# A change to a kernel

A Trainium2 kernel in raw Bass. Each change is traced through the code before it is run; then its result is given, and at the end why.

## The inputs

From the reference program:

~~~python
kernel_name = 'mk_seq_preln_d1_jaxref_r8_8eafc3'
~~~

The reference program's inputs, by name, type and shape:

~~~text
L0_attn_x: float32 [8, 512, 128]
L0_attn_in_proj_w: float32 [256, 128]
L0_attn_conv_w: float32 [128, 8]
L0_attn_conv_b: float32 [128]
L0_attn_x_proj_w: float32 [40, 128]
L0_attn_dt_proj_w: float32 [128, 8]
L0_attn_dt_proj_b: float32 [128]
L0_attn_A_log: float32 [128, 16]
L0_attn_D_param: float32 [128]
L0_attn_out_proj_w: float32 [128, 128]
L0_attn_ln1_g: float32 [128]
L0_attn_ln1_b: float32 [128]
L0_attn_ln2_g: float32 [128]
L0_attn_ln2_b: float32 [128]
L0_attn_w1: float32 [512, 128]
L0_attn_b1: float32 [512]
L0_attn_w2: float32 [128, 512]
L0_attn_b2: float32 [128]
L0_ffn_router_w: float32 [128, 8]
L0_ffn_w1: float32 [8, 128, 256]
L0_ffn_w2: float32 [8, 256, 128]
~~~

## The kernel

This version passes the check below. Parts that the changes do not touch are left out, as marked.

~~~python
import concourse.bass as bass
from concourse import mybir
from contextlib import ExitStack
FP32 = mybir.dt.float32
FP32R = mybir.dt.float32r
BF16 = mybir.dt.bfloat16
ALU = mybir.AluOpType
ACT = mybir.ActivationFunctionType
AX = mybir.AxisListType
NB, T, D = 8, 512, 128
P = 128
NT = T // P
NS = 16
KC = 8
HF = 4
NE, FE = 8, 2
EPS_LN, EPS_TOP = 1e-5, 1e-9
BCP = 96
V_CONVB, V_DTB, V_D, V_G1, V_B1, V_G2, V_B2, V_FB, V_ALOG = 0, 1, 2, 3, 4, 5, 6, 7, 11
NV = V_ALOG + NS
R_DBX, R_H, R_HC = 2, 4, 8
FIRST_ROUND, FULL_FROM, FULL_TO, ROUNDS = -2, 4, NB - 2, NB + 3
NORMS, FRONT, SCAN, MIDDLE, EXPERT, TAIL = range(6)
def stages(i):
    out = []
    for b in (i + 2, i + 1, i, i - 1, i - 2, i - 3):
        if isinstance(b, int) and not 0 <= b < NB:
            b = None
        out.append(b)
    return out
def rounds(engine, body):
    for i in range(FIRST_ROUND, FULL_FROM):
        body(i)
    with engine.Fori(FULL_FROM, FULL_TO) as i:
        body(i)
    for i in range(FULL_TO, ROUNDS):
        body(i)
def mamba_moe(nc, x, vecs, in_wT, conv_rows, xbc_wT, xdt_w, dt_wT, out_wT, w1T, w2T, b2, router_w,
              moe_w1, moe_w2, identity, select, tie_limit, out):
    ctx = ExitStack()
    with ctx:
        def sb(name, shape, dt=FP32):
            return ctx.enter_context(nc.sbuf_tensor(name, shape, dt))
        def sem(name):
            return ctx.enter_context(nc.semaphore(name))
        vec = sb("vec", [P, NV])
        inw = sb("inw", [P, 2 * D])
        convw = [sb(f"convw{k}", [P, KC, D], FP32R) for k in range(2)]
        zw = [sb(f"zw{k}", [P, D], FP32R) for k in range(2)]
# ... lines 50 to 60 left out
        m2w = sb("m2w", [P, NE, FE, D])
        ident = sb("ident", [P, P])
        sel = sb("sel", [BCP, 2 * NS], BF16)
        tie = sb("tie", [P, NE * NE])
        expA = sb("expA", [P, NS])
        negA = sb("negA", [P, NS])
        neghalf = sb("neghalf", [P, NT])
        xs = sb("xs", [P, NB * T])
        xa = sb("xa", [P, 4 * T])
        xc = sb("xc", [P, 2 * T])
        zs = sb("zs", [P, 2 * T])
        delta = sb("delta", [P, 2 * T])
        u = sb("u", [P, 2 * T])
        bc = sb("bc", [BCP, 2 * T], BF16)
        cw = sb("cw", [P, NB * NT * NE])
        stat = [sb(f"stat{k}", [P, NT, 6]) for k in range(4)]
        mv = [sb(f"mv{k}", [P, NT, 2]) for k in range(4)]
        vare = [sb(f"vare{k}", [P, NT]) for k in range(4)]
        rstd = [sb(f"rstd{k}", [P, NT]) for k in range(4)]
        xn1 = sb("xn1", [P, T])
        xnT = [sb(f"xnT{k}", [P, KC - 1 + T], FP32R) for k in range(2)]
        resid = sb("resid", [BCP, T])
        midp = sb("midp", [BCP, T], BF16)
        reld = sb("reld", [P, T])
        expd = sb("expd", [P, T])
        lnd = sb("lnd", [P, T])
# ... lines 87 to 93 left out
        x1 = sb("x1", [P, T])
        xn2 = sb("xn2", [P, T])
# ... lines 96 to 111 left out
        convf = hm[:, 0:KC * D // T, :].rearrange("p a (k e) -> p (a k) e", e=D)
        m1w = hid[:, :, :].rearrange("p k (e f) -> p (k e) f", f=FE * P)
        def bank(name):
            return ctx.enter_context(nc.psum_tensor(name, [P, T], FP32))
# ... lines 116 to 118 left out
        pO = bank("pO")
        w_loaded, x0_loaded, xr_loaded, wb_loaded = sem("w_loaded"), sem("x0_loaded"), sem("xr_loaded"), sem("wb_loaded")
        consts_set, expA_done, negA_done, convw_done = sem("consts_set"), sem("expA_done"), sem("negA_done"), sem("convw_done")
        deltaw_mm, deltaw_done = sem("deltaw_mm"), sem("deltaw_done")
        stats_done = [sem(f"stats_done{k}") for k in range(4)]
        mv_done = [sem(f"mv_done{k}") for k in range(4)]
        vare_done = [sem(f"vare_done{k}") for k in range(4)]
        rstd_done = [sem(f"rstd_done{k}") for k in range(4)]
        norm_done = [sem(f"norm_done{k}") for k in range(4)]
        t1_mm, xnfull_done, xnhi_done, xnlo_done, conv_mm, xc_done = (
            sem("t1_mm"), sem("xnfull_done"), sem("xnhi_done"), sem("xnlo_done"), sem("conv_mm"), sem("xc_done"))
        convf_done, zw_split = sem("convf_done"), sem("zw_split")
        z_mm, zs_done, bc_mm, bchi_done = sem("z_mm"), sem("zs_done"), sem("bc_mm"), sem("bchi_done")
        resid_done, midp_done, bc_done = sem("resid_done"), sem("midp_done"), sem("bc_done")
        delta_mm, delta_read, expd_done, lnd_done = sem("delta_mm"), sem("delta_read"), sem("expd_done"), sem("lnd_done")
# ... lines 134 to 139 left out
        yg_done, out_mm, x1_done, xb_done, xx_done = sem("yg_done"), sem("out_mm"), sem("x1_done"), sem("xb_done"), sem("xx_done")
        t2_mm, x2T_done, hid_mm, hid_done, ffn_mm, res_done = (
            sem("t2_mm"), sem("x2T_done"), sem("hid_mm"), sem("hid_done"), sem("ffn_mm"), sem("res_done"))
        t3_mm, x3hi_done, x3T_done = sem("t3_mm"), sem("x3hi_done"), sem("x3T_done")
# ... lines 144 to 150 left out
        def of(t, b, n=T):
            places = t.shape[1] // n
            return t[:, bass.ds((b if places == NB else b % places) * n, n)]
        def tok(ap, j):
            return ap[:, j * D:(j + 1) * D]
        def apart(engine):
            engine.sem_inc(parted[engine.engine], 1)
        def B_bank(n):
            return pBC[2 * n % 3 if n < NS - 1 else 2]
        def C_bank(n):
            return pBC[(2 * n + 1) % 3 if n != NS - 2 else 0]
        def state_at(st, m):
            return (st[SCAN], m) if m < NS else (st[FRONT], m - NS)
        def slot_in(st, busy, idle):
            return busy if st[SCAN] is not None else idle
        FRONT_LOADS = 9
        BACK_LOADS = 7
# ... lines 168 to 172 left out
        def _(sp):
            sp.dma_start(xs4[:, 0], xv[:, 0]).then_inc(x0_loaded, 16)
            sp.dma_start(vec[:, :], vecs).then_inc(w_loaded, 16)
            sp.dma_start(ident[:, :], identity).then_inc(w_loaded, 16)
            sp.dma_start(inw[:, :], in_wT).then_inc(w_loaded, 16)
            sp.dma_start(convb, conv_rows.unsqueeze(0).broadcast_to([P, KC, D])).then_inc(w_loaded, 16)
            sp.dma_start(xbcw[:, :], xbc_wT).then_inc(w_loaded, 16)
            sp.dma_start(xdtw[:, :], xdt_w).then_inc(w_loaded, 16)
            sp.dma_start(dtw[:, :], dt_wT).then_inc(w_loaded, 16)
            sp.dma_start(sel[:, :], select).then_inc(w_loaded, 16)
            sp.dma_start(tie[:, :], tie_limit).then_inc(w_loaded, 16)
            sp.dma_start(xs4[:, 1:NB], xv[:, 1:NB]).then_inc(xr_loaded, 16)
            sp.dma_start(outw[:, :], out_wT).then_inc(wb_loaded, 16)
            sp.dma_start(f1w[:, :], w1T).then_inc(wb_loaded, 16)
            sp.dma_start(f2w[:, :, :], w2T).then_inc(wb_loaded, 16)
            sp.dma_start(b2all[:, :], b2.broadcast_to([P, D])).then_inc(wb_loaded, 16)
            sp.dma_start(rw[:, :], router_w).then_inc(wb_loaded, 16)
            sp.dma_start(m1w, moe_w1).then_inc(wb_loaded, 16)
            sp.dma_start(m2w[:, :, :, :], moe_w2).then_inc(wb_loaded, 16)
            with sp.Fori(0, NB) as b:
                sp.wait_ge(acc_done, b * NE + NE)
                sp.dma_start(ov[:, bass.ds(b, 1)], xs4[:, bass.ds(b, 1)]).then_inc(stored, 16)
            sp.wait_ge(stored, 16 * NB)
        HIDDEN_AT = [2, 4, 6, 8, 10, 12, 14, 16]
        SILU_AT = [3, 5, 7, 9, 11, 13, 15, 17]
        OUT_AT = [5, 7, 9, 11, 13, 15, 17, 19]
        WEIGH_AT = [6, 8, 10, 12, 14, 16, 18, 20]
        CONV_AT = (14, 14, 14, 15, 15, 16, 16, 16)
        FFN_AT = (12, 12, 13, 13)
        BANK = dict(t1=0, conv=0, bc=0, delta=0, z=0, h3=0, t3=1, router=1, out=1, t2=1, h0=1, h1=1, h2=1, ffn=1)
        def z_bank(st):
            return slot_in(st, BANK["z"], 1 - BANK["z"])
        def experts_at(slots, n, st):
            for e, slot in enumerate(slots):
                if slot < NS and slot == n and st[EXPERT] is not None:
                    yield st[EXPERT], e
                if slot >= NS and slot - NS == n and st[TAIL] is not None:
                    yield st[TAIL], e
        @block.tensor
        def _(pe):
# ... lines 213 to 220 left out
            def bank_of(st, k):
                return z_bank(st) if turns[k][0] == "z" else turns[k][3]
            def wait_bank(i, k):
                for back in range(1, 2 * len(turns)):
                    j = k - back
                    r = i if j >= 0 else i - 1
                    if isinstance(r, int) and r < FIRST_ROUND:
                        return
                    _, _, stage, _, read, per, nth = turns[j % len(turns)]
                    b = stages(r)[stage]
                    if bank_of(stages(r), j % len(turns)) == bank_of(stages(i), k) and b is not None:
                        pe.wait_ge(read, b * per + nth)
                        return
            def transpose4(dst, src, done):
                for j in range(NT):
                    last = nc.tensor.transpose(tok(dst, j), tok(src, j), ident[:, :])
                last.then_inc(done, 1)
# ... lines 238 to 301 left out
            def broadcast(row, bank, b, done):
                nc.tensor.matmul(bank[:, :], sel[:, row:row + 1].broadcast_to([BCP, P]), of(bc, b), start=True, stop=True).then_inc(done, 1)
            def broadcast_B(b, n):
                later = not isinstance(b, int) or b >= 1
# ... lines 306 to 317 left out
            def broadcast_C(b, n):
                if n == 0:
                    if not isinstance(b, int) or b >= 1:
                        pe.wait_ge(cs_done, b * NS)
                elif n == NS - 2:
                    pe.wait_ge(cs_done, b * NS + n)
                else:
                    pe.wait_ge(dBx_done, b * NS + n)
                broadcast(NS + n, C_bank(n), b, C_mm)
            def expert_hidden(b, e):
                if e == 0:
                    pe.wait_ge(x3T_done, b + 1)
                    if isinstance(b, int) and b == 0:
                        pe.wait_ge(m1w_split, 2)
                for f in range(FE):
                    if not isinstance(b, int) or b * NE + e >= 1:
                        pe.wait_ge(silu_done, b * NE * FE + e * FE + f - 1)
                    for k, (w, a) in enumerate(((0, 0), (1, 0), (0, 1))):
                        last = nc.tensor.matmul(pH[f][:, :], m1wp[w][:, e, f * P:(f + 1) * P], x3T[a][:, :],
                                                start=(k == 0), stop=(k == 2))
                    last.then_inc(ehid_mm, 1)
            def expert_out(b, e):
                pe.wait_ge(silu_done, b * NE * FE + e * FE + 2)
                if not isinstance(b, int) or b * NE + e >= 1:
                    pe.wait_ge(ym_done, b * NE + e)
                for j in range(NT):
                    for f in range(FE):
                        last = nc.tensor.matmul(tok(pO, j), hm[:, (e % 2) * FE + f, j * P:(j + 1) * P], m2w[:, e, f, :],
                                                start=(f == 0), stop=(f == FE - 1))
                last.then_inc(eout_mm, 1)
            def experts(st, n):
                for b, e in experts_at(HIDDEN_AT, n, st):
                    expert_hidden(b, e)
                for b, e in experts_at(OUT_AT, n, st):
                    expert_out(b, e)
            def body(i):
                st = stages(i)
                if isinstance(i, int) and i == 1:
                    pe.wait_ge(wb_loaded, 16 * BACK_LOADS)
                for n in range(NS):
                    b, m = state_at(st, n + 1)
                    if b is not None:
                        broadcast_C(b, m)
                    b, m = state_at(st, n + 2)
                    if b is not None:
                        broadcast_B(b, m)
                    if st[SCAN] is None and n == 2:
                        experts(st, n)
                    for k, (name, slots, stage, *_) in enumerate(turns):
                        for part, slot in enumerate(slots):
                            b = st[stage] if slot < NS else st[stage + 1]
                            if slot % NS == n and b is not None:
                                if part == 0:
                                    wait_bank(i, k)
                                product(st, name, b, part)
                    if not (st[SCAN] is None and n == 2):
                        experts(st, n)
            rounds(pe, body)
        @block.scalar
        def _(act):
            act.wait_ge(w_loaded, 16 * FRONT_LOADS)
            nc.scalar.activation(expA[:, :], vec[:, V_ALOG:V_ALOG + NS], ACT.Exp).then_inc(expA_done, 1)
            act.wait_ge(deltaw_mm, 1)
            nc.scalar.activation(deltaw[:, :], pG[0][:, 0:D], ACT.Copy).then_inc(deltaw_done, 1)
            DECAYS_AFTER = {13: (16, 17, 18)}
            def decays_before(i):
                if isinstance(i, int) and i == NB - 2:
                    return {4: (12, 13), 5: (14, 15), 14: (19, 20, 21), 15: (22, 23)}
                if isinstance(i, int) and i == NB - 1:
                    return {4: (8, 9, 10), 5: (11, 12), 10: (13, 14, 15)}
                return {4: (12, 13), 5: (14, 15), 14: (19, 20, 21, 22, 23), 15: (24, 25, 26, 27)}
            def decay(b, n):
                if n == 0:
                    act.wait_ge(delta_done, b + 1)
                    if isinstance(b, int) and b == 0:
                        act.wait_ge(negA_done, 1)
                if not isinstance(b, int) or b >= 1:
                    act.wait_ge(scan_done, (b - 1) * NS + n + 1)
                apart(act)
                nc.scalar.activation(dA[:, n, :], of(delta, b), ACT.Exp,
                                     scale=negA[:, n:n + 1]).then_inc(dA_done, 1)
            def body(i):
                st = stages(i)
                norms, front, middle, expert = st[NORMS], st[FRONT], st[MIDDLE], st[EXPERT]
                for n in range(NS):
                    b, m = state_at(st, n + 1)
                    if b is not None:
                        act.wait_ge(C_mm, b * NS + m + 1)
                        if not isinstance(b, int) or NS * b + m >= R_H:
                            act.wait_ge(hC_done, b * NS + m - R_H + 1)
                        nc.scalar.activation(cs[:, m % R_H, :], C_bank(m)[:, :], ACT.Copy).then_inc(cs_done, 1)
                    if norms is not None and n == 12:
                        act.wait_ge(t1_mm, norms + 1)
                        nc.scalar.activation(xn1[:, :], pG[BANK["t1"]][:, :], ACT.Identity,
                                             scale=vec[:, V_G1:V_G1 + 1], bias=vec[:, V_B1:V_B1 + 1]).then_inc(xnfull_done, 1)
                        if isinstance(norms, int) and norms == 0:
                            act.wait_ge(consts_set, 1)
                        else:
                            act.wait_ge(z_mm, norms)
                            act.wait_ge(conv_mm, norms)
                        act.wait_ge(xnfull_done, norms + 1)
                        nc.scalar.activation(xnT[0][:, KC - 1:], xn1[:, :], ACT.Copy).then_inc(xnhi_done, 1)
                    if expert is not None and n == 1:
                        act.wait_ge(t3_mm, expert + 1)
                        if not isinstance(expert, int) or expert >= 1:
                            act.wait_ge(ehid_mm, expert * NE * FE)
                        nc.scalar.activation(x3T[0][:, :], pG[BANK["t3"]][:, :], ACT.Copy).then_inc(x3hi_done, 1)
                    if front is not None and n == 2:
# ... lines 426 to 432 left out
                        nc.scalar.activation(of(xc, front), pG[BANK["conv"]][:, :], ACT.Silu,
                                             bias=vec[:, V_CONVB:V_CONVB + 1]).then_inc(xc_done, 1)
                    if front is not None and n == slot_in(st, 6, 8):
                        act.wait_ge(z_mm, front + 1)
# ... lines 437 to 444 left out
                    if front is not None and n == 3:
                        bias = vec[:, V_DTB:V_DTB + 1]
                        act.wait_ge(delta_mm, front + 1)
                        nc.scalar.activation(expd[:, :], pG[BANK["delta"]][:, :], ACT.Abs, bias=bias)
                        nc.scalar.activation(reld[:, :], pG[BANK["delta"]][:, :], ACT.Relu, bias=bias).then_inc(delta_read, 1)
                    if middle is not None and n == 6:
                        act.wait_ge(t2_mm, middle + 1)
                        nc.scalar.activation(x2T[:, :], pG[BANK["t2"]][:, :], ACT.Identity, scale=vec[:, V_G2:V_G2 + 1],
                                             bias=vec[:, V_B2:V_B2 + 1]).then_inc(x2T_done, 1)
                    if front is not None and n == 4:
                        act.wait_ge(delta_read, front + 1)
                        nc.scalar.activation(expd[:, :], expd[:, :], ACT.Exp, scale=-1.0).then_inc(expd_done, 1)
                    if front is not None and n == slot_in(st, 8, 4):
                        act.wait_ge(expd_done, front + 1)
                        nc.scalar.activation(lnd[:, :], expd[:, :], ACT.Ln, bias=1.0).then_inc(lnd_done, 1)
                    if expert is not None and n == 5:
                        act.wait_ge(rlog_done, expert + 1)
                        nc.scalar.activation(rexp[:, :, :], rlog[:, :, :], ACT.Exp).then_inc(rexp_done, 1)
                    for m in decays_before(i).get(n, ()):
                        b, m = state_at(st, m)
                        if b is not None:
                            decay(b, m)
                    for b, e in experts_at(SILU_AT, n, st):
                        for f in range(FE):
                            act.wait_ge(ehid_mm, b * NE * FE + e * FE + f + 1)
# ... lines 470 to 472 left out
                    if middle is not None and 7 <= n < 7 + HF:
# ... lines 474 to 477 left out
                        nc.scalar.activation(hid[:, k, :], pG[BANK[f"h{k}"]][:, :], ACT.Relu,
                                             bias=vec[:, V_FB + k:V_FB + k + 1]).then_inc(hid_done, 1)
                    if front is not None and n == 10:
                        act.wait_ge(resid_done, front + 1)
                        nc.scalar.activation(midp[64:96, :], resid[64:96, :], ACT.Copy).then_inc(midp_done, 1)
                        apart(act)
                        nc.scalar.activation(bc[32:64, bass.ds(front % 2 * T, T)], resid[32:64, :], ACT.Copy).then_inc(bc_done, 1)
                    for m in DECAYS_AFTER.get(n, ()):
                        b, m = state_at(st, m)
                        if b is not None:
                            decay(b, m)
            rounds(act, body)
        @block.vector
        def _(dve):
            for part in xnT:
                nc.vector.memset(part[:, 0:KC - 1].bitcast(FP32), 0.0)
            nc.vector.memset(neghalf[:, :], -0.5).then_inc(consts_set, 1)
            def split(parts, whole, done):
                nc.vector.tensor_copy(parts[0], whole).then_inc(done, 1)
                dve.wait_ge(done, 1)
                nc.vector.tensor_tensor(parts[1], whole, parts[0].bitcast(FP32), ALU.subtract).then_inc(done, 1)
            def statistics(k, b, src):
                apart(dve)
                for j in range(NT):
                    last = nc.vector.bn_stats(stat[k][:, j, :], tok(src, j))
                last.then_inc(stats_done[k], 1)
            def gather(k, b):
                dve.wait_ge(stats_done[k], b + 1)
                apart(dve)
                for j in range(NT):
                    last = nc.vector.bn_aggr(mv[k][:, j, :], stat[k][:, j, :])
                last.then_inc(mv_done[k], 1)
            def normalise(k, b, dst, src):
                dve.wait_ge(rstd_done[k], b + 1)
                apart(dve)
                for j in range(NT):
                    last = nc.vector.tensor_scalar(tok(dst, j), tok(src, j), mv[k][:, j, 0:1], rstd[k][:, j:j + 1],
                                                   ALU.subtract, ALU.mult)
                last.then_inc(norm_done[k], 1)
            def drive(b, n):
                if n == 0:
                    dve.wait_ge(u_done, b + 1)
                dve.wait_ge(B_mm, b * NS + n + 1)
                if not isinstance(b, int) or NS * b + n >= R_DBX:
                    dve.wait_ge(scan_done, b * NS + n - R_DBX + 1)
                nc.vector.tensor_tensor(dBx[:, n % R_DBX, :], of(u, b), B_bank(n)[:, :], ALU.mult).then_inc(dBx_done, 1)
            SUM_AT = (7, 11, 13)
            def sum_pairs(b, q):
                a = 4 * q % R_HC
                dve.wait_ge(hC_done, b * NS + 4 * q + 4)
                if not isinstance(b, int) or 4 * b + q >= 1:
                    dve.wait_ge(ysum_done, 4 * b + q)
                nc.vector.tensor_tensor(quad[:, :, :], hC[:, a:a + 2, :], hC[:, a + 2:a + 4, :], ALU.add).then_inc(quad_done, 1)
            def sum_quad(b, q):
                dve.wait_ge(quad_done, 4 * b + q + 1)
                nc.vector.tensor_tensor(quad[:, 0, :], quad[:, 0, :], quad[:, 1, :], ALU.add).then_inc(quarter_done, 1)
            def sum_total(b, q):
                dve.wait_ge(quarter_done, 4 * b + q + 1)
                if q == 0:
                    if not isinstance(b, int) or b >= 1:
                        dve.wait_ge(out_mm, b)
                    nc.vector.scalar_tensor_tensor(out=ysum[:, :], in0=of(xc, b), scalar=vec[:, V_D:V_D + 1],
                                                   in1=quad[:, 0, :], op0=ALU.mult, op1=ALU.add).then_inc(ysum_done, 1)
                else:
                    nc.vector.tensor_tensor(ysum[:, :], ysum[:, :], quad[:, 0, :],
                                            ALU.add).then_inc(ysum_done, 1)
            def router_head(b):
                dve.wait_ge(router_mm, b + 1)
                logits = pG[BANK["router"]][:, 0:NT * NE].rearrange("p (j e) -> p j e", j=NT)
                nc.vector.tensor_reduce(rmax[:, :], logits, AX.X, ALU.max).then_inc(rchain, 1)
                dve.wait_ge(rchain, R_CHAIN * b + 1)
                nc.vector.tensor_tensor(rlog[:, :, :], logits, rmax[:, :].unsqueeze(2).broadcast_to([P, NT, NE]),
                                        ALU.subtract).then_inc(rlog_done, 1)
            def router_tail(b):
                count = [1]
                def link(op):
                    count[0] += 1
                    op.then_inc(rchain, 1)
                    dve.wait_ge(rchain, R_CHAIN * b + count[0])
                def over_experts(t):
                    return t[:, :].unsqueeze(2).broadcast_to([P, NT, NE])
# ... lines 559 to 574 left out
                nc.vector.tensor_tensor(of(cw, b, NT * NE).rearrange("p (j e) -> p j e", j=NT), topp[:, :, :],
                                        over_experts(tinv), ALU.mult).then_inc(cw_done, 1)
            def weigh(b, e):
                dve.wait_ge(eout_mm, b * NE + e + 1)
                if e == 0:
                    dve.wait_ge(cw_done, b + 1)
                if not isinstance(b, int) or b * NE + e >= 2:
                    dve.wait_ge(acc_done, b * NE + e - 1)
                w = of(cw, b, NT * NE).rearrange("p (j e) -> p j e", j=NT)[:, :, e:e + 1].broadcast_to([P, NT, D])
                nc.vector.tensor_tensor(ym[:, e % 2, :].rearrange("p (j d) -> p j d", j=NT),
                                        pO[:, :].rearrange("p (j d) -> p j d", j=NT), w, ALU.mult).then_inc(ym_done, 1)
            def body(i):
                st = stages(i)
                norms, front, scan, middle, expert = st[:TAIL]
                for n in range(NS):
# ... lines 590 to 593 left out
                        sum_quad(scan, SUM_AT.index(n - 1))
                    if middle is not None and n == 3:
                        dve.wait_ge(x1_done, middle + 1)
                        statistics(2, middle, x1)
                    if norms is not None and n == 4:
                        gather(0, norms)
                    if norms is not None and n == slot_in(st, 9, 5):
                        dve.wait_ge(norm_done[0], norms + 1)
                        statistics(1, norms, of(xa, norms))
                    if middle is not None and n == 15:
                        gather(3, middle)
                    if scan is not None:
                        dve.wait_ge(dBx_done, scan * NS + n + 1)
                        dve.wait_ge(dA_done, scan * NS + n + 1)
                        if not isinstance(scan, int) or NS * scan + n >= R_H:
                            dve.wait_ge(hC_done, scan * NS + n - R_H + 1)
                        nc.vector.tensor_tensor_scan(hs[:, n % R_H, :], dA[:, n, :], dBx[:, n % R_DBX, :], 0.0,
                                                     ALU.mult, ALU.add).then_inc(scan_done, 1)
                    if middle is not None and n == 3:
                        gather(2, middle)
                    if norms is not None and n == slot_in(st, 9, 5):
                        gather(1, norms)
                    if scan is not None and n - 1 in SUM_AT:
                        sum_total(scan, SUM_AT.index(n - 1))
                    if n == 5 and expert is not None:
                        router_tail(expert)
                    if n == 8 and front is not None:
                        dve.wait_ge(bchi_done, front + 1)
                        nc.vector.tensor_tensor(resid[:, :], pG[BANK["bc"]][0:BCP, :], of(bc, front),
                                                ALU.subtract).then_inc(resid_done, 1)
                    for b, e in experts_at(WEIGH_AT, n, st):
                        weigh(b, e)
# ... lines 626 to 629 left out
                    if n == 1 and expert is not None:
                        dve.wait_ge(x3hi_done, expert + 1)
                        nc.vector.tensor_tensor(x3T[1][:, :], pG[BANK["t3"]][:, :], x3T[0][:, :].bitcast(FP32),
                                                ALU.subtract).then_inc(x3T_done, 1)
                    if n == 2 and middle is not None:
                        dve.wait_ge(out_mm, middle + 1)
                        if not isinstance(middle, int) or middle >= 1:
                            dve.wait_ge(xx_done, middle)
                        nc.vector.tensor_tensor(x1[:, :], of(xa, middle), pG[BANK["out"]][:, :], ALU.add).then_inc(x1_done, 1)
                    if n == 4:
                        if middle is not None:
                            if not isinstance(middle, int) or middle >= 1:
                                dve.wait_ge(t3_mm, middle)
                            normalise(2, middle, xn2, x1)
                        if expert is not None:
                            router_head(expert)
                    if n == slot_in(st, 8, 5) and front is not None:
                        dve.wait_ge(expd_done, front + 1)
                        apart(dve)
                        nc.vector.tensor_scalar(of(delta, front), expd[:, :], 1.0, None, ALU.add).then_inc(onepd_done, 1)
                    if n == 11 and front is not None:
                        dve.wait_ge(midp_done, front + 1)
                        nc.vector.tensor_tensor(bc[64:96, bass.ds(front % 2 * T, T)], resid[64:96, :], midp[64:96, :],
                                                ALU.subtract).then_inc(bc_done, 1)
                    if n == slot_in(st, 9, 5) and front is not None:
                        dve.wait_ge(onepd_done, front + 1)
                        dve.wait_ge(lnd_done, front + 1)
                        nc.vector.scalar_tensor_tensor(out=lnd[:, :], in0=of(delta, front), scalar=-1.0, in1=lnd[:, :],
                                                       op0=ALU.add, op1=ALU.subtract).then_inc(g_done, 1)
                        dve.wait_ge(g_done, front + 1)
                        dve.wait_ge(limit_done, front + 1)
# ... lines 661 to 668 left out
                    if isinstance(i, int) and i == FIRST_ROUND + 1 and n == 12:
                        dve.wait_ge(expA_done, 1)
                        nc.vector.tensor_scalar(negA[:, :], expA[:, :], -1.0, None, ALU.mult).then_inc(negA_done, 1)
                        dve.wait_ge(wb_loaded, 16 * BACK_LOADS)
                        split([w[:, :] for w in rwp], rw[:, :], rw_split)
                        split([w[:, :, :] for w in m1wp], m1w, m1w_split)
                    if n == slot_in(st, 8, 4) and norms is not None:
                        normalise(0, norms, of(xa, norms), of(xs, norms))
                    if n == slot_in(st, 11, 6) and norms is not None:
                        if not isinstance(norms, int) or norms >= 1:
                            dve.wait_ge(xnhi_done, norms)
                            dve.wait_ge(xnlo_done, norms)
                        normalise(1, norms, xn1, of(xa, norms))
                        if isinstance(i, int) and i == FIRST_ROUND:
                            dve.wait_ge(convf_done, 1)
                            split([w[:, :, :] for w in convw], convf, convw_done)
                            split([w[:, :] for w in zw], inw[:, D:2 * D], zw_split)
                    if n == 14 and middle is not None:
                        dve.wait_ge(ffn_mm, middle + 1)
                        dve.wait_ge(xx_done, middle + 1)
                        nc.vector.tensor_tensor(of(xs, middle), of(xs, middle), pG[BANK["ffn"]][:, :], ALU.add).then_inc(res_done, 1)
                        dve.wait_ge(res_done, middle + 1)
                        statistics(3, middle, of(xs, middle))
                    if scan is not None and n in SUM_AT:
                        sum_pairs(scan, SUM_AT.index(n))
                    if n == 15 and middle is not None:
                        dve.wait_ge(t2_mm, middle + 1)
                        normalise(3, middle, xn2, of(xs, middle))
            rounds(dve, body)
        @block.gpsimd
        def _(pool):
            pool.wait_ge(consts_set, 1)
            def inverse_deviation(k, b):
                pool.wait_ge(mv_done[k], b + 1)
                apart(pool)
                nc.gpsimd.tensor_scalar(vare[k][:, :], mv[k][:, :, 1], EPS_LN, 1.0, ALU.add, ALU.mult).then_inc(vare_done[k], 1)
                pool.wait_ge(vare_done[k], b + 1)
                nc.gpsimd.tensor_tensor(rstd[k][:, :], vare[k][:, :], neghalf[:, :], ALU.pow).then_inc(rstd_done[k], 1)
            def add_expert(b, e):
                pool.wait_ge(ym_done, b * NE + e + 1)
                if not isinstance(b, int) or b * NE + e >= 1:
                    pool.wait_ge(acc_done, b * NE + e)
                apart(pool)
                nc.gpsimd.tensor_tensor(of(xs, b), of(xs, b), ym[:, e % 2, :], ALU.add).then_inc(acc_done, 1)
            def body(i):
                st = stages(i)
                norms, front, scan, middle = st[NORMS], st[FRONT], st[SCAN], st[MIDDLE]
                for n in range(NS):
                    if scan is not None:
                        pool.wait_ge(scan_done, scan * NS + n + 1)
                        pool.wait_ge(cs_done, scan * NS + n + 1)
                        if not isinstance(scan, int) or NS * scan + n >= R_HC:
                            pool.wait_ge(quad_done, 4 * scan + n // 4 - 1)
                        nc.gpsimd.tensor_tensor(hC[:, n % R_HC, :], hs[:, n % R_H, :], cs[:, n % R_H, :],
                                                ALU.mult).then_inc(hC_done, 1)
                    if n == 0 and middle is not None:
                        pool.wait_ge(ysum_done, 4 * middle + 4)
                        apart(pool)
                        nc.gpsimd.tensor_tensor(ysum[:, :], ysum[:, :], of(zs, middle), ALU.mult).then_inc(yg_done, 1)
                    if n == 3 and middle is not None:
                        inverse_deviation(2, middle)
                    if n == 4 and middle is not None:
                        pool.wait_ge(xb_done, middle + 1)
                        apart(pool)
                        nc.gpsimd.tensor_tensor(of(xs, middle), of(xs, middle), x1[:, :], ALU.add).then_inc(xx_done, 1)
                    if n == 11 and front is not None:
                        pool.wait_ge(norm_done[0], front + 1)
                        if isinstance(front, int) and front == 0:
                            pool.wait_ge(wb_loaded, 16 * BACK_LOADS)
                        apart(pool)
                        whole = of(xs, front).rearrange("p (j d) -> p j d", j=NT)
                        nc.gpsimd.tensor_tensor(whole, whole, b2all[:, :].unsqueeze(1).broadcast_to([P, NT, D]),
                                                ALU.add).then_inc(xb_done, 1)
                    if n == 4 and norms is not None:
                        inverse_deviation(0, norms)
                    if n == slot_in(st, 9, 4) and norms is not None:
                        inverse_deviation(1, norms)
                        if isinstance(i, int) and i == FIRST_ROUND:
                            pool.wait_ge(w_loaded, 16 * FRONT_LOADS)
                            nc.gpsimd.tensor_tensor(convf, inw[:, 0:D].unsqueeze(1).broadcast_to([P, KC, D]),
                                                    convb, ALU.mult).then_inc(convf_done, 1)
                    if n == slot_in(st, 7, 5) and front is not None:
                        pool.wait_ge(expd_done, front + 1)
                        apart(pool)
                        nc.gpsimd.tensor_tensor(of(u, front), expd[:, :], expd[:, :], ALU.mult).then_inc(limit_done, 1)
                        nc.gpsimd.tensor_tensor(reld[:, :], reld[:, :], expd[:, :], ALU.add).then_inc(relu_e_done, 1)
                    if n == slot_in(st, 10, 5) and front is not None:
                        pool.wait_ge(glim_done, front + 1)
                        pool.wait_ge(relu_e_done, front + 1)
                        apart(pool)
                        nc.gpsimd.tensor_tensor(of(delta, front), reld[:, :], lnd[:, :], ALU.subtract).then_inc(delta_done, 1)
                        pool.wait_ge(delta_done, front + 1)
                        apart(pool)
                        nc.gpsimd.tensor_tensor(of(u, front), of(delta, front), of(xc, front), ALU.mult).then_inc(u_done, 1)
                    if n == 14 and middle is not None:
                        inverse_deviation(3, middle)
                    for b, e in experts_at(WEIGH_AT, n, st):
                        add_expert(b, e)
                    if n == 12 and norms is not None:
                        pool.wait_ge(xnhi_done, norms + 1)
                        nc.gpsimd.tensor_tensor(xnT[1][:, KC - 1:], xn1[:, :], xnT[0][:, KC - 1:].bitcast(FP32),
                                                ALU.subtract).then_inc(xnlo_done, 1)
            rounds(pool, body)
R_CHAIN = 8
def kernel(**inputs):
# ... lines 774 to 804 left out
    args = [nc.dram_tensor(f"in_{k}", v.shape, mybir.dt.from_np(v.dtype), kind="ExternalInput").ap()
            for k, v in arrays.items()]
    out = nc.dram_tensor("out_0", (NB, T, D), FP32, kind="ExternalOutput").ap()
# ... lines 808 to 811 left out
~~~

## The check

Each version is built for the chip and then run in the instruction-level simulator with its race detector on. The run must end, and the outputs must be finite and agree with the reference within bounds. A version can fail by a data race, a semaphore race, a deadlock, NaN or inf, wrong values, a read of memory that it has not written, or a refusal by the build. The simulator fills memory that was never written with NaN and refuses most reads of bytes that still belong to an earlier tile.

## Change 1, to the kernel above

~~~diff
--- before.py
+++ after.py
@@ -15,6 +15,8 @@
 HF = 4
 NE, FE = 8, 2
 EPS_LN, EPS_TOP = 1e-5, 1e-9
+EPS_PAIR = EPS_LN * EPS_LN / (1.0 + EPS_LN)
+PAIR_GAIN = (1.0 + EPS_LN) ** -0.5
 BCP = 96
 V_CONVB, V_DTB, V_D, V_G1, V_B1, V_G2, V_B2, V_FB, V_ALOG = 0, 1, 2, 3, 4, 5, 6, 7, 11
 NV = V_ALOG + NS
@@ -64,7 +66,8 @@
         tie = sb("tie", [P, NE * NE])
         expA = sb("expA", [P, NS])
         negA = sb("negA", [P, NS])
-        neghalf = sb("neghalf", [P, NT])
+        neghalf = sb("neghalf", [P, 2, NT])
+        gain1 = sb("gain1", [P, 1])
         xs = sb("xs", [P, NB * T])
         xa = sb("xa", [P, 4 * T])
         xc = sb("xc", [P, 2 * T])
@@ -75,8 +78,9 @@
         cw = sb("cw", [P, NB * NT * NE])
         stat = [sb(f"stat{k}", [P, NT, 6]) for k in range(4)]
         mv = [sb(f"mv{k}", [P, NT, 2]) for k in range(4)]
-        vare = [sb(f"vare{k}", [P, NT]) for k in range(4)]
-        rstd = [sb(f"rstd{k}", [P, NT]) for k in range(4)]
+        vare = [sb(f"vare{k}", [P, 3 if k == 0 else 2, NT]) for k in range(4)]
+        rstd = [sb(f"rstd{k}", [P, 2 if k == 0 else 1, NT]) for k in range(4)]
+        shift = [sb(f"shift{k}", [P, 2 if k == 0 else 1, NT]) for k in range(4)]
         xn1 = sb("xn1", [P, T])
         xnT = [sb(f"xnT{k}", [P, KC - 1 + T], FP32R) for k in range(2)]
         resid = sb("resid", [BCP, T])
@@ -122,8 +126,10 @@
         deltaw_mm, deltaw_done = sem("deltaw_mm"), sem("deltaw_done")
         stats_done = [sem(f"stats_done{k}") for k in range(4)]
         mv_done = [sem(f"mv_done{k}") for k in range(4)]
+        gain1_done = sem("gain1_done")
         vare_done = [sem(f"vare_done{k}") for k in range(4)]
         rstd_done = [sem(f"rstd_done{k}") for k in range(4)]
+        shift_done = [sem(f"shift_done{k}") for k in range(4)]
         norm_done = [sem(f"norm_done{k}") for k in range(4)]
         t1_mm, xnfull_done, xnhi_done, xnlo_done, conv_mm, xc_done = (
             sem("t1_mm"), sem("xnfull_done"), sem("xnhi_done"), sem("xnlo_done"), sem("conv_mm"), sem("xc_done"))
@@ -396,6 +402,14 @@
                 apart(act)
                 nc.scalar.activation(dA[:, n, :], of(delta, b), ACT.Exp,
                                      scale=negA[:, n:n + 1]).then_inc(dA_done, 1)
+            def normalise(k, b, dst, src):
+                h, q = (0, k) if k < 2 else (k, 0)
+                act.wait_ge(shift_done[h], b + 1)
+                apart(act)
+                for j in range(NT):
+                    last = nc.scalar.activation(tok(dst, j), tok(src, j), ACT.Identity,
+                                                scale=rstd[h][:, q, j:j + 1], bias=shift[h][:, q, j:j + 1])
+                last.then_inc(norm_done[k], 1)
             def body(i):
                 st = stages(i)
                 norms, front, middle, expert = st[NORMS], st[FRONT], st[MIDDLE], st[EXPERT]
@@ -406,10 +420,21 @@
                         if not isinstance(b, int) or NS * b + m >= R_H:
                             act.wait_ge(hC_done, b * NS + m - R_H + 1)
                         nc.scalar.activation(cs[:, m % R_H, :], C_bank(m)[:, :], ACT.Copy).then_inc(cs_done, 1)
+                    if norms is not None and n == slot_in(st, 7, 11):
+                        if not isinstance(norms, int) or norms >= 1:
+                            act.wait_ge(xnhi_done, norms)
+                            act.wait_ge(xnlo_done, norms)
+                        normalise(1, norms, xn1, of(xs, norms))
+                    if norms is not None and n == slot_in(st, 9, 11):
+                        if not isinstance(norms, int) or norms >= 4:
+                            act.wait_ge(x1_done, norms - 3)
+                        normalise(0, norms, of(xa, norms), of(xs, norms))
                     if norms is not None and n == 12:
                         act.wait_ge(t1_mm, norms + 1)
+                        if isinstance(norms, int) and norms == 0:
+                            act.wait_ge(gain1_done, 1)
                         nc.scalar.activation(xn1[:, :], pG[BANK["t1"]][:, :], ACT.Identity,
-                                             scale=vec[:, V_G1:V_G1 + 1], bias=vec[:, V_B1:V_B1 + 1]).then_inc(xnfull_done, 1)
+                                             scale=gain1[:, 0:1], bias=vec[:, V_B1:V_B1 + 1]).then_inc(xnfull_done, 1)
                         if isinstance(norms, int) and norms == 0:
                             act.wait_ge(consts_set, 1)
                         else:
@@ -460,6 +485,10 @@
                     if expert is not None and n == 5:
                         act.wait_ge(rlog_done, expert + 1)
                         nc.scalar.activation(rexp[:, :, :], rlog[:, :, :], ACT.Exp).then_inc(rexp_done, 1)
+                    if middle is not None and n == 5:
+                        if not isinstance(middle, int) or middle >= 1:
+                            act.wait_ge(t3_mm, middle)
+                        normalise(2, middle, xn2, x1)
                     for m in decays_before(i).get(n, ()):
                         b, m = state_at(st, m)
                         if b is not None:
@@ -486,12 +515,15 @@
                         b, m = state_at(st, m)
                         if b is not None:
                             decay(b, m)
+                    if middle is not None and n == 15:
+                        act.wait_ge(t2_mm, middle + 1)
+                        normalise(3, middle, xn2, of(xs, middle))
             rounds(act, body)
         @block.vector
         def _(dve):
             for part in xnT:
                 nc.vector.memset(part[:, 0:KC - 1].bitcast(FP32), 0.0)
-            nc.vector.memset(neghalf[:, :], -0.5).then_inc(consts_set, 1)
+            nc.vector.memset(neghalf[:, :, :], -0.5).then_inc(consts_set, 1)
             def split(parts, whole, done):
                 nc.vector.tensor_copy(parts[0], whole).then_inc(done, 1)
                 dve.wait_ge(done, 1)
@@ -503,17 +535,12 @@
                 last.then_inc(stats_done[k], 1)
             def gather(k, b):
                 dve.wait_ge(stats_done[k], b + 1)
+                if not isinstance(b, int) or b >= 1:
+                    dve.wait_ge(shift_done[k], b)
                 apart(dve)
                 for j in range(NT):
                     last = nc.vector.bn_aggr(mv[k][:, j, :], stat[k][:, j, :])
                 last.then_inc(mv_done[k], 1)
-            def normalise(k, b, dst, src):
-                dve.wait_ge(rstd_done[k], b + 1)
-                apart(dve)
-                for j in range(NT):
-                    last = nc.vector.tensor_scalar(tok(dst, j), tok(src, j), mv[k][:, j, 0:1], rstd[k][:, j:j + 1],
-                                                   ALU.subtract, ALU.mult)
-                last.then_inc(norm_done[k], 1)
             def drive(b, n):
                 if n == 0:
                     dve.wait_ge(u_done, b + 1)
@@ -597,9 +624,6 @@
                         statistics(2, middle, x1)
                     if norms is not None and n == 4:
                         gather(0, norms)
-                    if norms is not None and n == slot_in(st, 9, 5):
-                        dve.wait_ge(norm_done[0], norms + 1)
-                        statistics(1, norms, of(xa, norms))
                     if middle is not None and n == 15:
                         gather(3, middle)
                     if scan is not None:
@@ -611,8 +635,6 @@
                                                      ALU.mult, ALU.add).then_inc(scan_done, 1)
                     if middle is not None and n == 3:
                         gather(2, middle)
-                    if norms is not None and n == slot_in(st, 9, 5):
-                        gather(1, norms)
                     if scan is not None and n - 1 in SUM_AT:
                         sum_total(scan, SUM_AT.index(n - 1))
                     if n == 5 and expert is not None:
@@ -635,12 +657,9 @@
                         dve.wait_ge(out_mm, middle + 1)
                         if not isinstance(middle, int) or middle >= 1:
                             dve.wait_ge(xx_done, middle)
+                            dve.wait_ge(norm_done[2], middle)
                         nc.vector.tensor_tensor(x1[:, :], of(xa, middle), pG[BANK["out"]][:, :], ALU.add).then_inc(x1_done, 1)
                     if n == 4:
-                        if middle is not None:
-                            if not isinstance(middle, int) or middle >= 1:
-                                dve.wait_ge(t3_mm, middle)
-                            normalise(2, middle, xn2, x1)
                         if expert is not None:
                             router_head(expert)
                     if n == slot_in(st, 8, 5) and front is not None:
@@ -672,17 +691,13 @@
                         dve.wait_ge(wb_loaded, 16 * BACK_LOADS)
                         split([w[:, :] for w in rwp], rw[:, :], rw_split)
                         split([w[:, :, :] for w in m1wp], m1w, m1w_split)
-                    if n == slot_in(st, 8, 4) and norms is not None:
-                        normalise(0, norms, of(xa, norms), of(xs, norms))
-                    if n == slot_in(st, 11, 6) and norms is not None:
-                        if not isinstance(norms, int) or norms >= 1:
-                            dve.wait_ge(xnhi_done, norms)
-                            dve.wait_ge(xnlo_done, norms)
-                        normalise(1, norms, xn1, of(xa, norms))
-                        if isinstance(i, int) and i == FIRST_ROUND:
-                            dve.wait_ge(convf_done, 1)
-                            split([w[:, :, :] for w in convw], convf, convw_done)
-                            split([w[:, :] for w in zw], inw[:, D:2 * D], zw_split)
+                    if isinstance(i, int) and i == FIRST_ROUND and n == 6:
+                        dve.wait_ge(w_loaded, 16 * FRONT_LOADS)
+                        nc.vector.tensor_scalar(gain1[:, :], vec[:, V_G1:V_G1 + 1], PAIR_GAIN, None,
+                                                ALU.mult).then_inc(gain1_done, 1)
+                        dve.wait_ge(convf_done, 1)
+                        split([w[:, :, :] for w in convw], convf, convw_done)
+                        split([w[:, :] for w in zw], inw[:, D:2 * D], zw_split)
                     if n == 14 and middle is not None:
                         dve.wait_ge(ffn_mm, middle + 1)
                         dve.wait_ge(xx_done, middle + 1)
@@ -691,19 +706,27 @@
                         statistics(3, middle, of(xs, middle))
                     if scan is not None and n in SUM_AT:
                         sum_pairs(scan, SUM_AT.index(n))
-                    if n == 15 and middle is not None:
-                        dve.wait_ge(t2_mm, middle + 1)
-                        normalise(3, middle, xn2, of(xs, middle))
             rounds(dve, body)
         @block.gpsimd
         def _(pool):
             pool.wait_ge(consts_set, 1)
-            def inverse_deviation(k, b):
+            def invert(k, b):
                 pool.wait_ge(mv_done[k], b + 1)
+                if not isinstance(b, int) or b >= 1:
+                    pool.wait_ge(norm_done[k], b)
+                    if k == 0:
+                        pool.wait_ge(norm_done[1], b)
                 apart(pool)
-                nc.gpsimd.tensor_scalar(vare[k][:, :], mv[k][:, :, 1], EPS_LN, 1.0, ALU.add, ALU.mult).then_inc(vare_done[k], 1)
+                eps = (EPS_LN, EPS_PAIR) if k == 0 else (EPS_LN,)
+                for q, e in enumerate(eps):
+                    nc.gpsimd.tensor_scalar(vare[k][:, q, :], mv[k][:, :, 1], e, 1.0, ALU.add, ALU.mult)
+                nc.gpsimd.tensor_scalar(vare[k][:, len(eps), :], mv[k][:, :, 0], -1.0, 0.0, ALU.mult, ALU.add).then_inc(vare_done[k], 1)
                 pool.wait_ge(vare_done[k], b + 1)
-                nc.gpsimd.tensor_tensor(rstd[k][:, :], vare[k][:, :], neghalf[:, :], ALU.pow).then_inc(rstd_done[k], 1)
+                nc.gpsimd.tensor_tensor(rstd[k][:, :, :], vare[k][:, 0:len(eps), :], neghalf[:, 0:len(eps), :], ALU.pow).then_inc(rstd_done[k], 1)
+                pool.wait_ge(rstd_done[k], b + 1)
+                nc.gpsimd.tensor_tensor(shift[k][:, :, :], rstd[k][:, :, :],
+                                        vare[k][:, len(eps), :].unsqueeze(1).broadcast_to([P, len(eps), NT]),
+                                        ALU.mult).then_inc(shift_done[k], 1)
             def add_expert(b, e):
                 pool.wait_ge(ym_done, b * NE + e + 1)
                 if not isinstance(b, int) or b * NE + e >= 1:
@@ -725,24 +748,23 @@
                         pool.wait_ge(ysum_done, 4 * middle + 4)
                         apart(pool)
                         nc.gpsimd.tensor_tensor(ysum[:, :], ysum[:, :], of(zs, middle), ALU.mult).then_inc(yg_done, 1)
-                    if n == 3 and middle is not None:
-                        inverse_deviation(2, middle)
                     if n == 4 and middle is not None:
                         pool.wait_ge(xb_done, middle + 1)
                         apart(pool)
                         nc.gpsimd.tensor_tensor(of(xs, middle), of(xs, middle), x1[:, :], ALU.add).then_inc(xx_done, 1)
                     if n == 11 and front is not None:
                         pool.wait_ge(norm_done[0], front + 1)
+                        pool.wait_ge(norm_done[1], front + 1)
                         if isinstance(front, int) and front == 0:
                             pool.wait_ge(wb_loaded, 16 * BACK_LOADS)
                         apart(pool)
                         whole = of(xs, front).rearrange("p (j d) -> p j d", j=NT)
                         nc.gpsimd.tensor_tensor(whole, whole, b2all[:, :].unsqueeze(1).broadcast_to([P, NT, D]),
                                                 ALU.add).then_inc(xb_done, 1)
+                    if n == 3 and middle is not None:
+                        invert(2, middle)
                     if n == 4 and norms is not None:
-                        inverse_deviation(0, norms)
-                    if n == slot_in(st, 9, 4) and norms is not None:
-                        inverse_deviation(1, norms)
+                        invert(0, norms)
                         if isinstance(i, int) and i == FIRST_ROUND:
                             pool.wait_ge(w_loaded, 16 * FRONT_LOADS)
                             nc.gpsimd.tensor_tensor(convf, inw[:, 0:D].unsqueeze(1).broadcast_to([P, KC, D]),
@@ -760,8 +782,8 @@
                         pool.wait_ge(delta_done, front + 1)
                         apart(pool)
                         nc.gpsimd.tensor_tensor(of(u, front), of(delta, front), of(xc, front), ALU.mult).then_inc(u_done, 1)
-                    if n == 14 and middle is not None:
-                        inverse_deviation(3, middle)
+                    if n == 15 and middle is not None:
+                        invert(3, middle)
                     for b, e in experts_at(WEIGH_AT, n, st):
                         add_expert(b, e)
                     if n == 12 and norms is not None:
~~~

### Trace

1. The hunks in order:
- Constants EPS_PAIR and PAIR_GAIN.
- `neghalf` becomes [P,2,NT]; `gain1` [P,1] is new.
- `vare`, `rstd` reshaped; `shift` new; semaphores `gain1_done`, `shift_done[0..3]`.
- ACT gets `normalise`: k=1 at n=7/11, k=0 at 9/11, k=2 at n=5, k=3 at n=15. The xn1 affine scale is now `gain1`.
- DVE loses `normalise`, `statistics(1)`, `gather(1)`. `gather` waits `shift_done`, the x1 write waits `norm_done[2]`, `gain1` and the conv splits sit at n=6 of round -2.
- Pool: `invert` replaces `inverse_deviation`. xb waits `norm_done[1]` too. k=3 moves from n=14 to n=15.

2. Arithmetic. The first norm gives variance v/(v+e), so the pair scales by (v+e(v+e))^-1/2 = (1+e)^-1/2 (v+e²/(1+e))^-1/2. That is PAIR_GAIN times the power with EPS_PAIR. PAIR_GAIN enters through `gain1` before the bias, which is the right place. The ACT form is rstd*x + (-mean*rstd), and `shift` is that product. The values agree up to rounding.

3. Shapes. For k=0: `vare` 3 rows, `rstd`, `shift` 2 rows, `len(eps)`=2. For k≥2: rows 2, 1, 1. `normalise` maps k=0,1 to h=0,q=0,1 and k=2,3 to h=k,q=0. Row q=1 holds EPS_PAIR, used for xn1. Pool reads and writes SBUF only. ACT scale and bias are [P,1] fp32 operands, the per-partition form the Trainium skill's ScalarE page describes. Growth is a few hundred bytes.

4. Who writes the new operands first? `neghalf` is set by DVE and Pool waits `consts_set`. `gain1` follows `w_loaded` 144 (nine loads, 9*16) and ACT waits `gain1_done` 1 at batch 0. All four new `shift` uses follow `shift_done[h] >= b+1`. Every byte is written before its read.

5. Pool chain, b=0: mv_done 1, row writes, vare_done 1, pow, rstd_done 1, product, shift_done 1. Only the last row write increments; the skill gives each Q7 core strict FIFO and completion over all eight cores, so the earlier rows are in. For b=1 Pool waits norm_done[0] and [1] >= 1, which follow shift_done 1, so overwriting `vare`, `rstd` and `shift` is ordered against both Pool and ACT readers. `gather(k,b)` waits shift_done >= b, so `mv` is free.

6. Does `stat` lose an ordering when DVE no longer waits `rstd_done`? For k=0, Pool's convf in round -2 and `limit_done` in round -1 come after `invert(0)`'s mv wait. In scan rounds a `hC_done` from Pool n≥5 does the same, and DVE waits it by n=9. k=2 is covered by norm_done[2] at the x1 write, and k=3 by the router chain. Closed.

7. xn1. ACT's write waits xnhi_done and xnlo_done at `norms`, so Pool's previous read is over; the previous transpose was covered by t1_mm before xnfull. The affine overwrites xn1 after t1_mm norms+1. xs: xb on Pool waits norm_done[0] and [1] at front+1, covering both new ACT reads.

8. xa has four slots. At norms=4 (round 2) slot 0 is rewritten after x1_done >= 1, the increment of batch 0's read in round 1. At norms=7 the wait is 4, covering batch 3, slot 3. Is xa visible to DVE's x1? Pool waited norm_done[0] before xb, then issued yg, PE waits on that path to out_mm, and DVE waits out_mm. The PE wait itself is in `product`, left out.

9. x1 and xn2. DVE's x1 write waits xx_done and norm_done[2] at middle. ACT's norm 2 waits t3_mm >= middle, the last read of the prior xn2; norm 3 waits t2_mm middle+1. ACT's xs read for norm 3 follows res_done through stats_done, mv_done and shift_done. The later expert add on xs follows t3, ehid, eout and ym, so it cannot overtake.

10. Deadlock at n=5? ACT first waits C_mm for m=6 (PE n=5), then rlog_done, then does norm 2. If PE's router turn came after t2, the loop would be rlog_done, router_mm, t2, norm_done[2], ACT. The turn list is left out, but BANK puts router and t2 both in bank 1, and t2 is read by ACT at n=6, after ACT's rlog_done wait at n=5. With t2 before router, `wait_bank` would already close a cycle in the passing code. Router therefore precedes t2.

11. A second form: t2 at PE slot 4 would block PE before C(6) at its n=5, and ACT n=5 would never reach norm 2. The t2 slot lies in `turns`, left out. At slot 5 or 6 PE has issued C(6) and B(7) first; B(7) shares bank 2 with C(5), copied by ACT at n=4. That closes those slots. Slot 4 is not shown.

12. t1: in scan rounds ACT writes xn1 at n=7, needing C(8) from PE n=7, while the old producer was DVE n=11, which needed later B products still. In rounds -2 and -1 ACT n=11 has no C wait, since `state_at` gives None until n=15. ACT already waited t1_mm at n=12, so moving the producer to n=11 adds no later dependency.

13. Norm 3: DVE gathers at n=15 before its scan. Pool n=15 needs scan 15 and cs 15 (ACT n=14), then inverts. ACT n=15 first copies C of the next batch, whose hC need is index 12 of the current one, then waits shift_done[3]. PE issued that C before any turn of slot 15. ACT's decays for n=15 precede norm 3. Nothing returns to ACT. In round 8 scan is None, and the chain is shorter.

14. Removed DVE waits: xnhi/xnlo guarded xn1 only, which DVE no longer writes; t3_mm and t2_mm guarded xn2 only. DVE's `x3T[1]` is protected by x3hi_done behind ACT's ehid_mm wait, and `delta` by the dA_done waits. The split of convw still follows convf_done, issued by Pool at n=4 of round -2, before DVE n=6.

15. Weighing. No fault shows. The riskiest new access is ACT's xn2 write at n=5, covered in memory by `act.wait_ge(t3_mm, middle)` and in progress by PE issuing C(6) ahead of t2. The unseen t2 slot leaves a small deadlock risk. The forecast is a pass.

Verdict before the run: it passes the check (chance of passing: 82 in 100).

### Result

The version passed the check. It also gave the right result on a Trainium2 chip.

## Why change 1 passed

A near version deadlocked:

~~~text
DeadlockException: Deadlock detected!
simulate(): machine quiescent with 21 timeline(s) still parked — deadlock:
  core 0 I-100: parked on SemWait { wait: SyncWait { sync_type: semaphore, id: 128, ant_name: Some("norm_done1"), wait_mode: sem_ge_imm, wait_value: Some(1), wait_reg: None }, receive_overhead_ns: 29 }
  core 0 I-2422: parked on SemWait { wait: SyncWait { sync_type: semaphore, id: 124, ant_name: Some("shift_done1"), wait_mode: sem_ge_imm, wait_value: Some(1), wait_reg: None }, receive_overhead_ns: 4 }
[cut]
~~~

From that version to this one (the hunks that bear on the fault; 4 others are left out):

~~~diff
--- before.py
+++ after.py
@@ -401,9 +404,10 @@
                                      scale=negA[:, n:n + 1]).then_inc(dA_done, 1)
             def normalise(k, b, dst, src):
-                act.wait_ge(shift_done[k], b + 1)
+                h, q = (0, k) if k < 2 else (k, 0)
+                act.wait_ge(shift_done[h], b + 1)
                 apart(act)
                 for j in range(NT):
                     last = nc.scalar.activation(tok(dst, j), tok(src, j), ACT.Identity,
-                                                scale=rstd[k][:, j:j + 1], bias=shift[k][:, j:j + 1])
+                                                scale=rstd[h][:, q, j:j + 1], bias=shift[h][:, q, j:j + 1])
                 last.then_inc(norm_done[k], 1)
             def body(i):
@@ -532,12 +536,10 @@
             def gather(k, b):
                 dve.wait_ge(stats_done[k], b + 1)
+                if not isinstance(b, int) or b >= 1:
+                    dve.wait_ge(shift_done[k], b)
                 apart(dve)
                 for j in range(NT):
                     last = nc.vector.bn_aggr(mv[k][:, j, :], stat[k][:, j, :])
                 last.then_inc(mv_done[k], 1)
-            def recentre(k, b):
-                dve.wait_ge(rstd_done[k], b + 1)
-                nc.vector.scalar_tensor_tensor(out=shift[k][:, :], in0=mv[0 if k < 2 else k][:, :, 0], scalar=-1.0,
-                                               in1=rstd[k][:, :], op0=ALU.mult, op1=ALU.mult).then_inc(shift_done[k], 1)
             def drive(b, n):
                 if n == 0:
@@ -659,9 +661,4 @@
                         nc.vector.tensor_tensor(x1[:, :], of(xa, middle), pG[BANK["out"]][:, :], ALU.add).then_inc(x1_done, 1)
                     if n == 4:
-                        if middle is not None:
-                            recentre(2, middle)
-                        if norms is not None:
-                            recentre(1, norms)
-                            recentre(0, norms)
                         if expert is not None:
                             router_head(expert)
@@ -710,15 +707,25 @@
                     if scan is not None and n in SUM_AT:
                         sum_pairs(scan, SUM_AT.index(n))
-                    if n == 15 and middle is not None:
-                        recentre(3, middle)
             rounds(dve, body)
         @block.gpsimd
         def _(pool):
+            pool.wait_ge(consts_set, 1)
             def invert(k, b):
-                pool.wait_ge(mv_done[0 if k < 2 else k], b + 1)
+                pool.wait_ge(mv_done[k], b + 1)
                 if not isinstance(b, int) or b >= 1:
                     pool.wait_ge(norm_done[k], b)
-                nc.gpsimd.tensor_scalar(rstd[k][:, :], mv[0 if k < 2 else k][:, :, 1], EPS_PAIR if k == 1 else EPS_LN, -0.5,
-                                        ALU.add, ALU.pow).then_inc(rstd_done[k], 1)
+                    if k == 0:
+                        pool.wait_ge(norm_done[1], b)
+                apart(pool)
+                eps = (EPS_LN, EPS_PAIR) if k == 0 else (EPS_LN,)
+                for q, e in enumerate(eps):
+                    nc.gpsimd.tensor_scalar(vare[k][:, q, :], mv[k][:, :, 1], e, 1.0, ALU.add, ALU.mult)
+                nc.gpsimd.tensor_scalar(vare[k][:, len(eps), :], mv[k][:, :, 0], -1.0, 0.0, ALU.mult, ALU.add).then_inc(vare_done[k], 1)
+                pool.wait_ge(vare_done[k], b + 1)
+                nc.gpsimd.tensor_tensor(rstd[k][:, :, :], vare[k][:, 0:len(eps), :], neghalf[:, 0:len(eps), :], ALU.pow).then_inc(rstd_done[k], 1)
+                pool.wait_ge(rstd_done[k], b + 1)
+                nc.gpsimd.tensor_tensor(shift[k][:, :, :], rstd[k][:, :, :],
+                                        vare[k][:, len(eps), :].unsqueeze(1).broadcast_to([P, len(eps), NT]),
+                                        ALU.mult).then_inc(shift_done[k], 1)
             def add_expert(b, e):
                 pool.wait_ge(ym_done, b * NE + e + 1)
@@ -755,5 +762,8 @@
                         nc.gpsimd.tensor_tensor(whole, whole, b2all[:, :].unsqueeze(1).broadcast_to([P, NT, D]),
                                                 ALU.add).then_inc(xb_done, 1)
+                    if n == 3 and middle is not None:
+                        invert(2, middle)
                     if n == 4 and norms is not None:
+                        invert(0, norms)
                         if isinstance(i, int) and i == FIRST_ROUND:
                             pool.wait_ge(w_loaded, 16 * FRONT_LOADS)
@@ -773,4 +783,6 @@
                         apart(pool)
                         nc.gpsimd.tensor_tensor(of(u, front), of(delta, front), of(xc, front), ALU.mult).then_inc(u_done, 1)
+                    if n == 15 and middle is not None:
+                        invert(3, middle)
                     for b, e in experts_at(WEIGH_AT, n, st):
                         add_expert(b, e)
~~~

The layer norms now run on ACT, so every one hangs on a chain that must be issued: DVE's `mv_done`, Pool's `rstd_done`, then `shift_done`. The passing version issues Pool's part of it with `invert(2, middle)`, `invert(0, norms)` and `invert(3, middle)`. One call for k=0 fills both rows of `rstd[0]` and `shift[0]`. ACT picks a row with `h, q = (0, k) if k < 2 else (k, 0)` and waits `shift_done[h]`, so norm 1 needs only `shift_done[0]`.

The near version defined `invert` on Pool but, by the printed diff, had no call to it. DVE's `recentre` waited `rstd_done[k]`, which only `invert` increments, and incremented `shift_done[k]` itself. In round -2 ACT meets norm 1 first at n=11. The message's I-2422, parked on `shift_done1` at 1, is likely that ACT wait. I-100, parked on `norm_done1` at 1, is likely PE's first-transpose wait, whose line is left out; DVE's wait on `rstd_done[1]` is not among the printed lines of the message. The rule comes from code and message: a `wait_ge` passes only if an issued instruction raises that semaphore to the value.

Reuse is closed too. `pool.wait_ge(norm_done[1], b)` and `norm_done[k]` guard `rstd` and `shift` against ACT's reads, and `dve.wait_ge(shift_done[k], b)` guards `mv`.

The trace in hindsight. Steps 4 and 5 decided it: each new read follows `shift_done[h]`, and the chain mv_done 1, vare_done 1, rstd_done 1, shift_done 1 is complete, the chain that lay broken in the near version. Steps 10 to 13 carried the deadlock argument.

Step 8 rested on PE's wait in `product`, and steps 10 and 11 on the slots in `turns`, both left out. The pass settles for the simulated run that no t2 slot stopped PE before C(6). The chip's right result was observed on its own; it shows the run ended there.

To carry over. When a change moves a per-batch chain to another engine through a new helper, check for each semaphore waited on that the helper raising it is actually called, with that index, before the first wait needs it.
